# A change to a kernel

A Trainium2 kernel in raw Bass. Each change is traced through the code before it is run; then its result is given, and at the end why.

## The inputs

From the reference program:

~~~python
kernel_name = 'mk_flamingo_gated_d1_seqx_r4_f62d6f'
~~~

The reference program's inputs, by name, type and shape:

~~~text
x: float32 [16, 100, 512]
ctx_2048: float32 [16, 361, 512]
mask_BxS2_bf1: bool [16, 361]
g_xattn: float32 [1]
g_ffn: float32 [1]
L0_xattn_Wq: float32 [512, 512]
L0_xattn_Wk: float32 [512, 128]
L0_xattn_Wv: float32 [512, 128]
L0_xattn_Wo: float32 [512, 512]
L0_ffn_w_gate: float32 [2048, 512]
L0_ffn_w_up: float32 [2048, 512]
L0_ffn_w_down: float32 [512, 2048]
L0_ffn_ln_weight: float32 [2048]
~~~

## The kernel

This version passes the check below. Parts that the changes do not touch are left out, as marked.

~~~python
from contextlib import ExitStack
import concourse.bass as bass
from concourse import mybir
F32 = mybir.dt.float32
F32R = mybir.dt.float32r
BF16 = mybir.dt.bfloat16
U8 = mybir.dt.uint8
U16 = mybir.dt.uint16
ALU = mybir.AluOpType
ACT = mybir.ActivationFunctionType
AX_X = mybir.AxisListType.X
P = 128
B, SQ, D = 16, 100, 512
SK = 361
SKP = SK + 1
CT_BUFS = 3
G, HPG, DH = 4, 4, 32
H = G * HPG
HQ = HPG * SQ
C = D // P
CTW = C * SK + 1
F = 2048
FC = F // P
NJ = F // 512
T = B * SQ
NT, TAIL = T // P, T % P
KT = 121
KT_AT = [0, 120, 240]
KT_USED = [120, 120, 121]
UNITS = len(KT_AT) * G
PAIRS = H // 2
ROWS_S = 3 * DH + 5
ROWS = ROWS_S + 2
XG = 4
WCH = 3 * C
QCH = 1024
QN = WCH * F // QCH
MASKED = float(2 ** 100)
ROUND = float(1.5 * 2 ** 23)
MIDDLE = 2 ** 14
LN_EPS, Q_EPS, RMS_EPS = 1e-5, 1e-5, 1e-6
ABS_EARLY = 4
ABS_STEP = 1
SCORES_STEP = 12
SCORES_EACH = PAIRS // (B - SCORES_STEP)
QK_STEPS = [6, 9, 11]
STORED_K = 2 * SKP * 4
QUANT_BYTES = QCH * 2
OLD_PAIRS = 3
NORMALISE_BEHIND = [1, 2, 3]
BEHIND = {0: [("s", 1)], 1: [("v", 2)], 2: [("s", 2)],
          3: [("t", 0), ("t", 1)], 4: [("t", 2), ("t", 3)], 5: [("t", 4), ("t", 5), ("v", 0), ("t", 6)],
          6: [("t", 7), ("s", 0), ("t", 8)], 7: [("t", 9), ("v", 1), ("t", 10), ("t", 11)]}
UNITS_OLD = sum(kind == "t" for u in range(OLD_PAIRS) for kind, _ in BEHIND[u])
def flamingo_block(nc, x, ctx_t, mask, gates, wq, wk, wv, wo, w_ffn, ln_w, alibi_q, alibi_k, eye, out):
    base = (nc.sbuf_base + 31) // 32 * 32
    place = [base]
    def at(offset, name, shape, dt):
        return nc.alloc_sbuf_tensor_at(name, shape, dt, offset=offset)
    def size(shape, dt):
        n = 2 if dt == BF16 else 4
        for s in shape[1:]:
            n *= s
        return (n + 31) // 32 * 32
    def new(name, shape, dt):
        t = at(place[0], name, shape, dt)
        place[0] += size(shape, dt)
        return t
    def over(start, *specs):
        got = []
        for name, shape, dt in specs:
            got.append(at(start, name, shape, dt))
            start += size(shape, dt)
        return got, start
    ident = new("ident", [P, P], F32)
    small = new("small", [P, 224], F32)
    ones_keys = new("ones_keys", [P, DH], F32)
# ... lines 78 to 98 left out
    r_p = place[0]
    p_t = new("p_t", [KT, UNITS, HQ], F32)
    (cth1, ctl1), e = over(r_p, ("cth1", [P, CTW], F32R), ("ctl1", [P, CTW], F32R))
    cth, ctl = [cth0, cth1], [ctl0, ctl1]
# ... lines 103 to 112 left out
    abs_bufs = [abs_a0, abs_a1, *abs_b]
    (xl0, xl1, xt0), e = over(r_v, ("xl0", [P, C, HQ], F32R), ("xl1", [P, C, HQ], F32R), ("xt0", [SQ, XG, D], F32))
    assert e <= r_c
    (xh0, xt1), r_x = over(r_p, ("xh0", [P, C, HQ], F32R), ("xt1", [SQ, XG, D], F32))
    assert r_x <= end_a
    xh, xl = [xh0, xh1], [xl0, xl1]
    xt = [xt0, xt1]
    nm_q = new("nm_q", [SQ, 2 * H], F32R)
    nm_t = new("nm_t", [2 * H, SQ], F32R)
    row_max = new("row_max", [SQ, H], F32)
    inv_sum = new("inv_sum", [P, HQ], F32)
    sum_kept = new("sum_kept", [P, HQ], F32)
# ... lines 125 to 147 left out
    def cols(n):
        used[0] += n
        assert used[0] <= small.shape[1]
        return small[:, used[0] - n:used[0]]
# ... lines 152 to 167 left out
    q_scratch = nc.dram_tensor("q_scratch", [B, 2, P, HQ], F32, kind="Internal").ap()
    m_scratch = nc.dram_tensor("m_scratch", [B, SK], F32, kind="Internal").ap()
# ... lines 170 to 172 left out
    with ctx:
        def psum(name, shape):
            return ctx.enter_context(nc.psum_tensor(name, shape, F32))
        def sem(name):
            return ctx.enter_context(nc.semaphore(name))
        bank = [psum(f"bank{i}", [P, 512]) for i in range(4)]
        wide = [psum(f"wide{i}", [P, 2, 512]) for i in range(2)]
        bank4 = [wide[0][:, 0, :], wide[0][:, 1, :], wide[1][:, 0, :], wide[1][:, 1, :]]
        pool_passed, dve_passed = sem("pool_passed"), sem("dve_passed")
        const_in = sem("const_in")
# ... lines 183 to 213 left out
        s_done, s_maxed = sem("s_done"), sem("s_maxed")
        nm_split, nm_turned, nm_ready, nm_in = sem("nm_split"), sem("nm_turned"), sem("nm_ready"), sem("nm_in")
        st_done, exp_done = sem("st_done"), sem("exp_done")
        pv_value, pv_done, o_ready = sem("pv_value"), sem("pv_done"), sem("o_ready")
        log_ready, inv_ready, newton_step = sem("log_ready"), sem("inv_ready"), sem("newton_step")
# ... lines 219 to 233 left out
        out_stored = [sem(f"out_stored{i}") for i in range(2)]
        def pairs_loop(eng, first, count, step):
            with eng.Fori(0, count // 2) as i:
                for j in range(2):
                    step(i * 2 + (first + j), (first + j) % 2, i + (first + j) // 2)
        def abs_buffer(n):
            return n % 2 if n < ABS_EARLY else 2 + n % 2
        def abs_count(n):
            return (n if n < ABS_EARLY else n - ABS_EARLY) // 2 + 1
        def triples_loop(eng, first, count, step):
            with eng.Fori(0, count // 3) as i:
                for j in range(3):
                    step(i * 3 + (first + j), (first + j) % 3, i + (first + j) // 3)
        def ffn_steps(eng, step):
            for t in range(3):
                step(t, t % 2, t // 2)
            pairs_loop(eng, 3, 6, step)
            for t, rows in ((9, (P, P, P)), (10, (P, P, TAIL)), (11, (P, TAIL, 0)), (12, (TAIL, 0, 0))):
                step(t, t % 2, t // 2, *rows)
        block = ctx.enter_context(nc.Block())
        @block.sync
        def _(sp):
            def load_x(s):
                if s >= 2:
                    sp.wait_ge(xt_done, (s - 1) * C)
                sp.dma_start(xt[s % 2][:, :, :], x[s * XG:(s + 1) * XG].rearrange("b q d -> q b d")).then_inc(x_in[s % 2], 16)
            for k in range(XG):
                sp.dma_start(xt[0][:, k, :], x[k]).then_inc(x_first[k], 16)
            for dst, src in ((ident[:, :], eye), (gate_in, gates.rearrange("(a n) -> a n", a=1).broadcast_to([P, 2])),
                             (aq_f[96:101, :, :], alibi_q), (ak_f[96:103, :, :], alibi_k), (mask_u[:, :], mask)):
                sp.dma_start(dst, src).then_inc(const_in, 16)
# ... lines 265 to 273 left out
            def store_q(s):
                sp.wait_ge(qh_ready, (s + 1) * HPG)
                sp.wait_ge(ql_ready, (s + 1) * HPG)
                for k in range(XG):
                    sp.dma_start(q_scratch[s * XG + k].rearrange("t p n -> p t n"),
                                 qhl[s % 2][:, k, :, :].bitcast(F32)).then_inc(q_stored[s % 2], 16)
            def load_ct(b):
                if b >= CT_BUFS:
                    sp.wait_ge(v_done, b - CT_BUFS + 1)
                    sp.wait_ge(ctl_ready, b - CT_BUFS + 1)
                sp.dma_start(ct[b % CT_BUFS][:, 0:C * SK], ctx_t[b].rearrange("(p c) s -> p (c s)", p=P)).then_inc(ct_in[b % CT_BUFS], 16)
# ... lines 285 to 290 left out
            def load_qk(b, slot):
                q, n = q_scratch[bass.ds(b, 1)], "o t (d g) n -> (o t d) g n"
                for rows, src in ((qs[slot][0:2 * DH], q), (qs[slot][2 * DH:3 * DH], q[:, 0:1])):
                    sp.dma_start(rows.bitcast(F32), src.rearrange(n, g=G)).then_inc(qk_in[slot], 16)
                for third, part in enumerate((0, 0, 1)):
                    sp.dma_start(ks[slot][DH * third:DH * (third + 1)].bitcast(F32),
                                 k_all[:, bass.ds(b, 1), part, :].rearrange("p o n -> p (o n)").bitcast(F32)).then_inc(qk_in[slot], 16)
                sp.dma_start(ks[slot][100:101, :, 0:SK].bitcast(F32),
                             m_scratch[bass.ds(b, 1)].rearrange("(o g) n -> o g n", g=1).broadcast_to([1, G, SK])).then_inc(qk_in[slot], 16)
            def load_v(b, slot):
                sp.dma_start(v_slot[slot][:, :], v_all[:, bass.ds(b, 1), :].rearrange("p o n -> p (o n)")).then_inc(v_in[slot], 16)
# ... lines 302 to 319 left out
            def store_max(b, slot):
                sp.wait_ge(nm_ready, b + 1)
                for part in range(2):
                    sp.dma_start(qs[slot][ROWS_S + part:ROWS_S + part + 1, :, :].bitcast(F32).rearrange("p g (h q) -> p (g h) q", h=HPG),
                                 nm_t[H * part:H * part + H, :].bitcast(F32)).then_inc(nm_in, 16)
            def attention_step(b, slot, turn):
                store_max(b - 1, (slot + 2) % 3)
                if not (isinstance(b, int) and (b == 1 or b + 1 >= B)):
                    sp.wait_ge(st_done, (b - 1) * UNITS)
                    load_qk(b + 1, (slot + 1) % 3)
                    sp.wait_ge(pv_done, (b - 1) * 3)
                    load_v(b + 1, (slot + 1) % 3)
# ... lines 332 to 336 left out
            def load_xb(t, par, rows=P):
                if not (isinstance(t, int) and t < 2):
                    sp.wait_ge(x1_ready, t - 1)
                sp.dma_start(xb[par][0:rows, :], x_rows[bass.ds(t * P, rows)]).then_inc(xb_in[par], 16)
# ... lines 341 to 343 left out
            def store_out(t, par, rows=P):
                sp.wait_ge(out_ready, t + 1)
                sp.dma_start(out_rows[bass.ds(t * P, rows)], ob[par][0:rows, :]).then_inc(out_stored[par], 16)
            def ffn_step(t, par, turn):
                load_xb(t + 2, par)
                store_out(t, par)
# ... lines 350 to 357 left out
        def _(pool):
            def passed():
                pool.sem_inc(pool_passed, 1)
            def x_rstd(s, par, turn):
                pool.wait_ge(mv_done, (s + 1) * XG)
                passed()
                nc.gpsimd.tensor_scalar(var_eps[par][0:SQ, :], mv[par][0:SQ, 1:2 * XG:2], LN_EPS, None, ALU.add).then_inc(var_set, 1)
                pool.wait_ge(var_set, s + 1)
                nc.gpsimd.tensor_tensor(rstd[par][0:SQ, :], var_eps[par][0:SQ, :],
                                        minus_half[0:SQ, :].broadcast_to([SQ, XG]), ALU.pow).then_inc(rstd_set, 1)
            pool.wait_ge(consts_set, 1)
            for s in range(B // XG):
# ... lines 370 to 373 left out
            def load_quant(n):
                nc.gpsimd.dma_start(quant_in[n % 2][:, :], w_ffn[n // 2, :, n % 2 * QCH:(n % 2 + 1) * QCH]).then_inc(quant_loaded[n % 2], 16)
# ... lines 376 to 392 left out
            def ln_rstd(t, rows=P):
                pool.wait_ge(ln_step, t * 2 + 2)
                passed()
                nc.gpsimd.tensor_scalar(f_ve[0:rows], f_mv[0:rows, 1:2], LN_EPS, None, ALU.add).then_inc(f_rstd_set, 1)
                pool.wait_ge(f_rstd_set, t * 2 + 1)
                nc.gpsimd.tensor_tensor(f_rstd[0:rows], f_ve[0:rows], minus_half[0:rows], ALU.pow).then_inc(f_rstd_set, 1)
            def o_low(t, rows=P):
                pool.wait_ge(oh_ready, t + 1)
                nc.gpsimd.tensor_tensor(ol[:, :, 0:rows], o_t[:, :, bass.ds(t * P, rows)], oh[:, :, 0:rows].bitcast(F32),
                                        ALU.subtract).then_inc(ol_ready, 1)
            def weigh(t, par, blocks, rows=P):
                for j in blocks:
                    if j == 0 and not (isinstance(t, int) and t < 2):
                        pool.wait_ge(y_turned, (t - 1) * 2)
                    pool.wait_ge(h_done, t * NJ + (j + 1))
                    c = slice(512 * j, 512 * j + 512)
                    nc.gpsimd.tensor_tensor(z[par][0:rows, c], h[0:rows, c], lnw[0:rows, c], ALU.mult).then_inc(z_done, 1)
            def rms(t, rows=P):
                pool.wait_ge(rms_sum_set, t + 1)
                passed()
                nc.gpsimd.tensor_scalar(f_var[0:rows], f_cc[0:rows], RMS_EPS, None, ALU.add).then_inc(rms_var_set, 1)
                pool.wait_ge(rms_var_set, t + 1)
                nc.gpsimd.tensor_tensor(f_r[0:rows], f_var[0:rows], minus_half[0:rows], ALU.pow).then_inc(rms_set, 1)
            def keep_x1(t, par, turn, rows=P):
                pool.wait_ge(x1_ready, t + 1)
                if not (isinstance(t, int) and t < 2):
                    pool.wait_ge(out_stored[par], turn * 16)
                passed()
                nc.gpsimd.tensor_copy(ob[par][0:rows, :], x1[par][0:rows, :]).then_inc(x1_kept, 1)
            def ffn_step(t, par, turn, rows=P, ahead=P, ahead2=P):
                weigh(t, par, (0, 1), rows)
                if ahead:
                    ln_rstd(t + 1, ahead)
                weigh(t, par, (2, 3), rows)
                rms(t, rows)
                keep_x1(t, par, turn, rows)
                if ahead2:
                    o_low(t + 2, ahead2)
# ... lines 431 to 436 left out
        def _(act):
            def copy_high(dst, src, scale=1.0):
                return nc.scalar.activation(dst, src, ACT.Identity, scale=scale)
            def x_high(s):
                for c in range(C):
                    act.wait_ge(xt_done, s * C + (c + 1))
                    if c == 0 and s > 1:
                        act.wait_ge(q_done, (s - 1) * HPG)
                    copy_high(xh[s % 2][:, c, :], bank[c][:, 0:HQ]).then_inc(xh_ready, 1)
            def load_abs(n):
                if n >= 2 and n not in (ABS_EARLY, ABS_EARLY + 1):
                    act.wait_ge(abs_done, n - 1)
                if n in (ABS_EARLY, ABS_EARLY + 1):
                    act.wait_ge(q_stored[n % 2], 16 * (B // 2))
                buf = abs_buffer(n)
                act.dma_start(abs_bufs[buf][:, :], w_ffn[n]).then_inc(abs_loaded[buf], 16)
            def sum_abs(n):
                buf = abs_buffer(n)
                act.wait_ge(abs_loaded[buf], 16 * abs_count(n))
                nc.scalar.activation(abs_bufs[buf][:, :], abs_bufs[buf][:, :], ACT.Abs,
                                     accum_out=w_abs[:, n:n + 1]).then_inc(abs_done, 1)
            def q_high(s):
                for h in range(HPG):
                    act.wait_ge(q_done, s * HPG + (h + 1))
                    if h == 0 and s > 1:
                        act.wait_ge(q_stored[s % 2], 16 * XG * (s // 2))
                    copy_high(qhl[s % 2][:, :, 0, h * SQ:(h + 1) * SQ], bank4[h][:, 0:HQ].rearrange("p (b q) -> p b q", b=XG),
                              scale=float(DH) ** -0.5).then_inc(qh_ready, 1)
            act.wait_ge(wq_in, 16)
            copy_high(wq_h[:, :, :], wq_f[:, :, :]).then_inc(wq_high, 1)
            x_high(0)
            load_abs(0)
            load_abs(1)
            x_high(1)
            act.wait_ge(wkv_in, 32 * C)
            copy_high(wk_h[:, :, :], wk_f[:, :, :]).then_inc(wk_high, 1)
            act.wait_ge(const_in, 80)
            nc.scalar.activation(gate_t, gate_in, ACT.Tanh).then_inc(gate_done, 1)
            for s in range(B // XG):
                q_high(s)
                if s + 2 < B // XG:
                    x_high(s + 2)
                sum_abs(s)
                if s + 2 < ABS_EARLY:
                    load_abs(s + 2)
            def split_ctx(b):
                act.wait_ge(ct_in[b % CT_BUFS], 16 * (b // CT_BUFS + 1))
                if b >= 2:
                    act.wait_ge(k_done, b - 1)
                copy_high(cth[b % 2][:, :], ct[b % CT_BUFS][:, :]).then_inc(cth_ready, 1)
            def ctx_step(b):
                n = b - ABS_STEP + ABS_EARLY
                if ABS_EARLY < n + 1 < WCH:
                    load_abs(n + 1)
                if b + 1 < B:
                    split_ctx(b + 1)
                act.wait_ge(v_done, b + 1)
                copy_high(v_all[:, b, :], bank[2 + b % 2][0:KT, 0:3 * P]).then_inc(v_ready, 1)
                act.wait_ge(k_done, b + 1)
                copy_high(k_all[:, b, 0, :], bank[b % 2][:, 0:SKP]).then_inc(kh_ready, 1)
                if ABS_EARLY <= n < WCH:
                    sum_abs(n)
            nc.scalar.preload_act_table_set("natural_log_exp_and_others")
            act.wait_ge(pads_set, 1)
            load_abs(ABS_EARLY)
            split_ctx(0)
            act.wait_ge(q_done, B // XG * HPG)
            for b in range(B):
                ctx_step(b)
            def exps(b, units, first=False):
                for j in units:
                    act.wait_ge(st_done, b * UNITS + (j + 1))
                    if j % G == 0 and not first:
                        act.wait_ge(pv_done, b * 3 - (2 - j // G))
                    nc.scalar.activation(p_t[:, j, :], bank[j % 2][0:KT, 0:HQ], ACT.Exp).then_inc(exp_done, 1)
            def turned_max(b, first=False):
                act.wait_ge(nm_turned, b + 1)
                if not first:
                    act.wait_ge(nm_in, b * 32)
                copy_high(nm_t[:, :], wide[1][0:2 * H, 0, 400:400 + SQ]).then_inc(nm_ready, 1)
            def keep_pv(b):
                act.wait_ge(pv_done, b * 3 + 3)
                if not (isinstance(b, int) and b == 0):
                    act.wait_ge(newton_step, b * 2 - 1)
                nc.scalar.activation(sum_kept[:, :], bank[3][:, 0:HQ], ACT.Identity).then_inc(o_copied, 1)
                nc.scalar.activation(o_t[:, :, bass.ds(b * SQ, SQ)], bank[2][:, 0:HQ].rearrange("p (h q) -> p h q", h=HPG),
                                     ACT.Identity).then_inc(o_copied, 1)
            def log_sums(b):
                act.wait_ge(o_copied, b * 2 + 1)
                if not (isinstance(b, int) and b == 0):
                    act.wait_ge(o_ready, b)
                nc.scalar.activation(log_sum[:, :], sum_kept[:, :], ACT.Ln).then_inc(log_ready, 1)
            def inverse_sums(b):
                act.wait_ge(log_ready, b + 1)
                nc.scalar.activation(inv_sum[:, :], log_sum[:, :], ACT.Exp, scale=-1.0).then_inc(inv_ready, 1)
            def o_high(t, rows=P):
                if isinstance(t, int) and t < 2:
                    act.wait_ge(o_ready, 2 if t == 0 else B)
                if not (isinstance(t, int) and t == 0):
                    act.wait_ge(wo_done, t)
                copy_high(oh[:, :, 0:rows], o_t[:, :, bass.ds(t * P, rows)]).then_inc(oh_ready, 1)
            def xq_round(t, rows=P):
                act.wait_ge(scales_ready, t + 1)
                if not (isinstance(t, int) and t == 0):
                    act.wait_ge(xq_turned, t)
                nc.scalar.activation(xq_f[0:rows, :], xd[0:rows, :], ACT.Identity, bias=round_mid[0:rows],
                                     scale=f_s[0:rows]).then_inc(xq_rounded, 1)
            def xq_out(t, rows=P):
                act.wait_ge(xq_turned, t + 1)
                turned = (wide[1][:, 0, :] if isinstance(t, int) and t == 0 else bank[2][:, :]).bitcast(U16)
                nc.scalar.activation(xq[:, :, 0:rows], turned[:, 0:C * P].rearrange("p (c n) -> p c n", c=C)[:, :, 0:rows],
                                     ACT.Identity, bias=minus_mid).then_inc(xq_ready, 1)
            late, early = range(UNITS - UNITS_OLD, UNITS), range(UNITS - UNITS_OLD)
            turned_max(0, first=True)
            exps(0, early, first=True)
            turned_max(1)
            exps(0, late, first=True)
            keep_pv(0)
            exps(1, early)
            act.wait_ge(wo_in, 16)
            copy_high(wo_h[:, :, :], wo_f[:, :, :]).then_inc(wo_high, 1)
            def attention_step(b):
                turned_max(b - 1)
                exps(b - 2, late)
                log_sums(b - 3)
                inverse_sums(b - 3)
                keep_pv(b - 2)
                exps(b - 1, early)
            with act.Fori(3, B) as b:
                attention_step(b)
            o_high(0)
            attention_step(B)
            exps(B - 1, late)
            log_sums(B - 2)
            inverse_sums(B - 2)
            xq_round(0)
            xq_out(0)
            keep_pv(B - 1)
            log_sums(B - 1)
            inverse_sums(B - 1)
            def silu(t, par, j, rows=P):
                if j == 0:
                    act.wait_ge(c_ready, t * 3 + 1)
                act.wait_ge(gu_done, t * NJ + (j + 1))
                if not (isinstance(t, int) and t == 0 and j < 2):
                    act.wait_ge(h_done, t * NJ + (j - 1))
                nc.scalar.activation(silu_g[j % 2][0:rows, :], wide[j % 2][0:rows, 0, :], ACT.Silu,
                                     scale=f_cg[par][0:rows]).then_inc(silu_done, 1)
            def square(t, n, rows):
                act.wait_ge(h_done, t * NJ + 2 * (n + 1))
                if not (isinstance(t, int) and t == 0 and n == 0):
                    act.wait_ge(sq_done, t * 2 + n)
                if n == 0 and not (isinstance(t, int) and t == 0):
                    act.wait_ge(rms_sum_set, t)
                nc.scalar.activation(sq_junk[0:rows, :], h[0:rows, F // 2 * n:F // 2 * (n + 1)], ACT.Square,
                                     accum_out=f_ssq[0:rows, n:n + 1]).then_inc(sq_done, 1)
            def y_round(t, par, rows=P):
                act.wait_ge(qs_ready, t + 1)
                for n in range(2):
                    half = z[par][0:rows, F // 2 * n:F // 2 * (n + 1)]
                    nc.scalar.activation(half, half, ACT.Identity, bias=round_mid[0:rows],
                                         scale=f_qs[par][0:rows]).then_inc(y_ready, 1)
            def yq_out(t, n, rows=P):
                act.wait_ge(y_turned, t * 2 + (n + 1))
                if n == 0 and not (isinstance(t, int) and t == 0):
                    act.wait_ge(down_done, t)
                nc.scalar.activation(yq[:, 8 * n:8 * n + 8, 0:rows],
                                     bank[2 + n][:, :].bitcast(U16).rearrange("p (c n) -> p c n", c=8)[:, :, 0:rows],
                                     ACT.Identity, bias=minus_mid).then_inc(yq_ready, 1)
            o_high(1)
# ... lines 607 to 632 left out
        def _(dve):
# ... lines 634 to 642 left out
            def stats_x(s, par):
                if s > 0:
                    dve.wait_ge(x_in[par], 16 * ((s + 1) // 2))
                for k in range(XG):
                    if s == 0:
                        dve.wait_ge(x_first[k], 16)
                    nc.vector.bn_stats(bn6[par][0:SQ, 6 * k:6 * k + 6], xt[par][:, k, :]).then_inc(bn_done, 1)
                for k in range(XG):
                    dve.wait_ge(bn_done, XG * s + k + 1)
                    nc.vector.bn_aggr(mv[par][0:SQ, 2 * k:2 * k + 2], bn6[par][0:SQ, 6 * k:6 * k + 6]).then_inc(mv_done, 1)
            def norm_x(s, par):
                dve.wait_ge(rstd_set, s + 1)
                for k in range(XG):
                    nc.vector.tensor_scalar(xt[par][:, k, :], xt[par][:, k, :], mv[par][0:SQ, 2 * k:2 * k + 1],
                                            rstd[par][0:SQ, k:k + 1], ALU.subtract, ALU.mult).then_inc(xn_ready, 1)
            def x_low(s):
                for c in range(C):
                    dve.wait_ge(xh_ready, s * C + c + 1)
                    nc.vector.tensor_tensor(xl[s % 2][:, c, :], bank[c][:, 0:HQ], xh[s % 2][:, c, :].bitcast(F32), ALU.subtract).then_inc(xl_ready, 1)
            def q_low(s):
                for h in range(HPG):
                    dve.wait_ge(qh_ready, s * HPG + h + 1)
                    nc.vector.scalar_tensor_tensor(
                        out=qhl[s % 2][:, :, 1, h * SQ:(h + 1) * SQ], in0=bank4[h][:, 0:HQ].rearrange("p (b q) -> p b q", b=XG),
                        scalar=float(DH) ** -0.5, in1=qhl[s % 2][:, :, 0, h * SQ:(h + 1) * SQ].bitcast(F32),
                        op0=ALU.mult, op1=ALU.subtract).then_inc(ql_ready, 1)
            def constant_rows():
                for i in range(3):
                    nc.vector.tensor_copy(qs[i][96:101, :, :], aq_f[96:101, :, :]).then_inc(alibi_set, 1)
                    nc.vector.tensor_copy(ks[i][96:103, :, :], ak_f[96:103, :, :]).then_inc(alibi_set, 1)
            stats_x(0, 0)
            norm_x(0, 0)
            dve.wait_ge(wq_high, 1)
            nc.vector.tensor_tensor(wq_l[:, :, :], wq_f[:, :, :], wq_h[:, :, :].bitcast(F32), ALU.subtract).then_inc(wq_low, 1)
            x_low(0)
            stats_x(1, 1)
            dve.wait_ge(const_in, 80)
            nc.vector.tensor_scalar(mask_r[:, :], mask_u[:, :], -1.0, MASKED, ALU.add, ALU.mult).then_inc(mask_set, 1)
            norm_x(1, 1)
            x_low(1)
            stats_x(2, 0)
            dve.wait_ge(wk_high, 1)
            nc.vector.tensor_tensor(wk_l[:, :, :], wk_f[:, :, :], wk_h[:, :, :].bitcast(F32), ALU.subtract).then_inc(wk_low, 1)
            norm_x(2, 0)
            q_low(0)
            x_low(2)
            stats_x(3, 1)
            norm_x(3, 1)
            q_low(1)
            x_low(3)
            q_low(2)
            q_low(3)
            def ctx_low(b):
                dve.wait_ge(cth_ready, b + 1)
                nc.vector.tensor_tensor(ctl[b % 2][:, :], ct[b % CT_BUFS][:, :], cth[b % 2][:, :].bitcast(F32), ALU.subtract).then_inc(ctl_ready, 1)
            def ctx_step(b):
                if b + 1 < B:
                    ctx_low(b + 1)
                dve.wait_ge(kh_ready, b + 1)
                nc.vector.tensor_tensor(k_all[:, b, 1, :], bank[b % 2][:, 0:SKP], k_all[:, b, 0, :].bitcast(F32), ALU.subtract).then_inc(kl_ready, 1)
            def weight_sums():
                dve.wait_ge(abs_done, WCH)
                nc.vector.tensor_reduce(w_sum, w_abs.rearrange("p (m c) -> p m c", m=3), AX_X, ALU.add).then_inc(wstat, 1)
            def weight_scales():
                dve.wait_ge(w_total, 1)
                nc.vector.tensor_scalar(w_mean, wide[1][:, 1, 0:3], 1.0 / (D * F), Q_EPS, ALU.mult, ALU.max).then_inc(wstat, 1)
                dve.wait_ge(wstat, 2)
                nc.vector.reciprocal(w_scale, w_mean).then_inc(w_scale_set, 1)
                nc.vector.tensor_scalar(w_g, w_mean[:, 0:1], 1.0 / 127.0, None, ALU.mult).then_inc(wstat, 1)
                nc.vector.tensor_scalar(w_u, w_mean[:, 1:2], 1.0 / 127.0, None, ALU.mult).then_inc(wstat, 1)
                dve.wait_ge(gate_done, 1)
                nc.vector.tensor_scalar(w_dg, w_mean[:, 2:3], gate_t[:, 1:2], 1.0 / 127.0, ALU.mult, ALU.mult).then_inc(wstat, 1)
            def largest_scores(b, u):
                dve.wait_ge(s_done, b * PAIRS + (u + 1))
                nc.vector.tensor_reduce(row_max[:, 2 * u:2 * u + 2], wide[u % 2][0:SQ, :, 0:SK], AX_X, ALU.max).then_inc(s_maxed, 1)
            ctx_low(0)
            for b in range(B):
                ctx_step(b)
                if b == 1:
                    constant_rows()
                if b == SCORES_STEP - 2:
                    weight_sums()
                if b == SCORES_STEP - 1:
                    weight_scales()
                if b >= SCORES_STEP:
                    for u in range(SCORES_EACH):
                        largest_scores(0, (b - SCORES_STEP) * SCORES_EACH + u)
            def maxima(b, among=()):
                for u in range(PAIRS):
                    largest_scores(b, u)
                    if u in among:
                        normalise(b - 3, among.index(u))
            def split_max(b, first=False):
                dve.wait_ge(s_maxed, b * PAIRS + PAIRS)
                if not first:
                    dve.wait_ge(nm_turned, b)
                nc.vector.tensor_scalar(nm_q[:, 0:H], row_max[:, :], -1.0, None, ALU.mult).then_inc(nm_split, 1)
                dve.wait_ge(nm_split, b * 2 + 1)
                nc.vector.scalar_tensor_tensor(out=nm_q[:, H:2 * H], in0=row_max[:, :], scalar=-1.0,
                                               in1=nm_q[:, 0:H].bitcast(F32), op0=ALU.mult, op1=ALU.subtract).then_inc(nm_split, 1)
            def normalise(b, step):
                if step == 0:
                    dve.wait_ge(inv_ready, b + 1)
                    nc.vector.tensor_tensor(log_sum[:, :], sum_kept[:, :], inv_sum[:, :], ALU.mult).then_inc(newton_step, 1)
                elif step == 1:
                    dve.wait_ge(newton_step, b * 2 + 1)
                    nc.vector.scalar_tensor_tensor(out=log_sum[:, :], in0=log_sum[:, :], scalar=2.0, in1=inv_sum[:, :],
                                                   op0=ALU.subtract, op1=ALU.mult).then_inc(newton_step, 1)
                else:
                    dve.wait_ge(newton_step, b * 2 + 2)
                    o = o_t[:, :, bass.ds(b * SQ, SQ)]
                    nc.vector.scalar_tensor_tensor(out=o, in0=o, scalar=-1.0, in1=log_sum[:, :].rearrange("p (h q) -> p h q", h=HPG),
                                                   op0=ALU.mult, op1=ALU.mult).then_inc(o_ready, 1)
            split_max(0, first=True)
            maxima(1)
            split_max(1)
            def attention_step(b):
                maxima(b, NORMALISE_BEHIND if not (isinstance(b, int) and b < 3) else ())
                split_max(b)
            attention_step(2)
            attention_step(3)
            dve.wait_ge(wo_high, 1)
            nc.vector.tensor_tensor(wo_l[:, :, :], wo_f[:, :, :], wo_h[:, :, :].bitcast(F32), ALU.subtract).then_inc(wo_low, 1)
            with dve.Fori(4, B) as b:
                attention_step(b)
            def residual(t, par, turn, rows=P):
                r = slice(0, rows)
                dve.wait_ge(wo_done, t + 1)
                dve.wait_ge(xb_in[par], turn * 16 + 16)
                if not (isinstance(t, int) and t < 2):
                    dve.wait_ge(x1_kept, t - 1)
                product = wide[0][:, 0, :] if isinstance(t, int) and t == 0 else bank[0][:, :]
                nc.vector.scalar_tensor_tensor(out=x1[par][r, :], in0=product[r, :], scalar=gate_t[r, 0:1], in1=xb[par][r, :],
                                               op0=ALU.mult, op1=ALU.add).then_inc(x1_ready, 1)
            def x1_stats(t, par, rows=P):
                dve.wait_ge(x1_ready, t + 1)
                nc.vector.bn_stats(f_bn[0:rows], x1[par][0:rows, :]).then_inc(ln_step, 1)
            def x1_mean_var(t, rows=P):
                dve.wait_ge(ln_step, t * 2 + 1)
                dve.sem_inc(dve_passed, 1)
                nc.vector.bn_aggr(f_mv[0:rows], f_bn[0:rows]).then_inc(ln_step, 1)
            def center(t, par, rows=P):
                r = slice(0, rows)
                dve.wait_ge(ln_step, t * 2 + 2)
                if not (isinstance(t, int) and t == 0):
                    dve.wait_ge(xq_rounded, t)
                nc.vector.tensor_scalar(xd[r, :], x1[par][r, :], f_mv[r, 0:1], None, ALU.subtract).then_inc(xd_ready, 1)
            def xd_largest(t, rows=P):
                r = slice(0, rows)
                dve.wait_ge(xd_ready, t + 1)
                nc.vector.tensor_reduce(f_am[r], xd[r, :], AX_X, ALU.max, apply_absolute_value=True).then_inc(scale_step, 1)
            def xq_scales(t, par, rows=P):
                r = slice(0, rows)
                dve.wait_ge(f_rstd_set, t * 2 + 2)
                dve.wait_ge(scale_step, t * 3 + 1)
                nc.vector.tensor_scalar(f_amc[r], f_am[r], f_rstd[r], Q_EPS, ALU.mult, ALU.max).then_inc(scale_step, 1)
                dve.wait_ge(scale_step, t * 3 + 2)
                nc.vector.reciprocal(f_inv[r], f_amc[r]).then_inc(scale_step, 1)
                nc.vector.tensor_scalar(f_cg[par][r], f_amc[r], w_g[r], None, ALU.mult).then_inc(c_ready, 1)
                dve.wait_ge(scale_step, t * 3 + 3)
                nc.vector.tensor_scalar(f_s[r], f_inv[r], f_rstd[r], 127.0, ALU.mult, ALU.mult).then_inc(scales_ready, 1)
            def h_factors(t, par, rows=P):
                r = slice(0, rows)
                nc.vector.tensor_scalar(f_c[par][r], f_amc[r], w_u[r], None, ALU.mult).then_inc(c_ready, 1)
                dve.wait_ge(c_ready, t * 3 + 2)
                nc.vector.tensor_scalar(f_c2[par][r], f_c[par][r], f_c[par][r], 1.0 / F, ALU.mult, ALU.mult).then_inc(c_ready, 1)
            def by_up(t, j, rows=P):
                r = slice(0, rows)
                dve.wait_ge(silu_done, t * NJ + (j + 1))
                if j == 0 and not (isinstance(t, int) and t == 0):
                    dve.wait_ge(z_done, t * NJ)
                    dve.wait_ge(sq_done, t * 2)
                nc.vector.tensor_tensor(h[r, 512 * j:512 * j + 512], silu_g[j % 2][r, :], wide[j % 2][r, 1, :], ALU.mult).then_inc(h_done, 1)
            def largest(t, par, n, rows=P):
                r = slice(0, rows)
                dve.wait_ge(z_done, t * NJ + 2 * (n + 1))
                nc.vector.tensor_reduce(f_zmax[r, n:n + 1], z[par][r, F // 2 * n:F // 2 * (n + 1)], AX_X, ALU.max,
                                        apply_absolute_value=True).then_inc(zmax_done, 1)
            def mean_square(t, par, rows=P):
                r = slice(0, rows)
                dve.wait_ge(sq_done, t * 2 + 2)
                dve.wait_ge(c_ready, t * 3 + 3)
                nc.vector.tensor_scalar(f_cc[r], f_ssq[r, 0:1], f_ssq[r, 1:2], f_c2[par][r], ALU.add, ALU.mult).then_inc(rms_sum_set, 1)
                dve.wait_ge(zmax_done, t * 2 + 2)
                nc.vector.tensor_reduce(f_zm[r], f_zmax[r], AX_X, ALU.max).then_inc(rms_step, 1)
            def h_scales(t, par, rows=P):
                r = slice(0, rows)
                n = t * 4
                dve.wait_ge(rms_set, t + 1)
                nc.vector.tensor_scalar(f_f[r], f_r[r], f_c[par][r], None, ALU.mult).then_inc(rms_step, 1)
                dve.wait_ge(rms_step, n + 2)
                nc.vector.tensor_scalar(f_ym[r], f_zm[r], f_f[r], Q_EPS, ALU.mult, ALU.max).then_inc(rms_step, 1)
                dve.wait_ge(rms_step, n + 3)
                nc.vector.reciprocal(f_yi[r], f_ym[r]).then_inc(rms_step, 1)
                nc.vector.tensor_scalar(f_dq[par][r], f_ym[r], w_dg[r], None, ALU.mult).then_inc(dq_ready, 1)
                dve.wait_ge(rms_step, n + 4)
                nc.vector.tensor_scalar(f_qs[par][r], f_yi[r], f_f[r], 127.0, ALU.mult, ALU.mult).then_inc(qs_ready, 1)
            def second_sublayer(t, par, rows=P):
                r = slice(0, rows)
                dve.wait_ge(down_done, t + 1)
                dve.wait_ge(x1_kept, t + 1)
                nc.vector.scalar_tensor_tensor(out=ob[par][r, :], in0=bank[1][r, :], scalar=f_dq[par][r], in1=ob[par][r, :],
                                               op0=ALU.mult, op1=ALU.add).then_inc(out_ready, 1)
            def ffn_step(t, par, turn, rows=P, ahead=P, ahead2=P):
# ... lines 847 to 869 left out
            x1_stats(0, 0)
            nc.vector.tensor_copy(ident_b[:, :], ident[:, :]).then_inc(ident_set, 1)
            x1_mean_var(0)
            center(0, 0)
            xd_largest(0)
            xq_scales(0, 0)
            h_factors(0, 0)
            for b in (B - 2, B - 1):
                for step in range(3):
                    normalise(b, step)
            ffn_steps(dve, ffn_step)
            second_sublayer(12, 0, TAIL)
        @block.tensor
        def _(pe):
            def three_pass(dst, pairs):
                last = len(pairs) * 3 - 1
                n = 0
                for (ah, al), (bh, bl) in pairs:
                    for a, b in ((ah, bh), (al, bh), (ah, bl)):
                        mm = nc.tensor.matmul(dst, a, b, start=(n == 0), stop=(n == last))
                        n += 1
                return mm
            def turn_x(s):
                for c in range(C):
                    for k in range(XG):
                        if c == 0:
                            pe.wait_ge(xn_ready, XG * s + k + 1)
                        if k == 0 and s > 0:
                            pe.wait_ge(xl_ready, C * (s - 1) + c + 1)
                        mm = nc.tensor.transpose(bank[c][:, k * SQ:(k + 1) * SQ], xt[s % 2][:, k, c * P:(c + 1) * P], ident[0:SQ, 0:SQ])
                    mm.then_inc(xt_done, 1)
            def project_q(s):
                pe.wait_ge(wq_low, 1)
                pe.wait_ge(xl_ready, C * (s + 1))
                for h in range(HPG):
                    if s > 0:
                        pe.wait_ge(ql_ready, HPG * (s - 1) + h + 1)
                    cs = slice(h * P, (h + 1) * P)
                    three_pass(bank4[h][:, 0:HQ], [((wq_h[:, c, cs], wq_l[:, c, cs]), (xh[s % 2][:, c, :], xl[s % 2][:, c, :]))
                                                   for c in range(C)]).then_inc(q_done, 1)
            pe.wait_ge(const_in, 80)
            turn_x(0)
            for s in range(B // XG):
                if s + 1 < B // XG:
                    turn_x(s + 1)
                project_q(s)
            def ctx_step(b):
                tile = ct[b % CT_BUFS]
                pe.wait_ge(ct_in[b % CT_BUFS], 16 * (b // CT_BUFS + 1))
                if b >= 2:
                    pe.wait_ge(v_ready, b - 1)
                for kt, k0 in enumerate(KT_AT):
                    for c in range(C):
                        mm = nc.tensor.matmul(bank[2 + b % 2][0:KT, kt * P:(kt + 1) * P], tile[:, c * SK + k0:c * SK + k0 + KT],
                                              wv_f[:, c, :], start=(c == 0), stop=(c == C - 1))
                mm.then_inc(v_done, 1)
                pe.wait_ge(ctl_ready, b + 1)
                if b >= 2:
                    pe.wait_ge(kl_ready, b - 1)
                three_pass(bank[b % 2][:, 0:SKP], [((wk_h[:, c, :], wk_l[:, c, :]),
                                                    (cth[b % 2][:, c * SK:c * SK + SKP], ctl[b % 2][:, c * SK:c * SK + SKP]))
                                                   for c in range(C)]).then_inc(k_done, 1)
            def weight_totals():
                pe.wait_ge(wstat, 1)
                pe.wait_ge(ql_ready, B // XG * HPG)
                nc.tensor.matmul(wide[1][:, 1, 0:3], ones_all[:, :], w_sum, start=True, stop=True).then_inc(w_total, 1)
            def scores(b, slot, turn, u, first):
                if u == 0:
                    pe.wait_ge(qk_in[slot], turn * 96 + 96)
                if first and u == 1:
                    pe.wait_ge(w_scale_set, 1)
                if not (first and u < 2):
                    pe.wait_ge(s_maxed, b * PAIRS + (u - 1))
                if u == 1 and not first:
                    pe.wait_ge(nm_ready, b)
                for k in range(2):
                    g, h = divmod(2 * u + k, HPG)
                    mm = nc.tensor.matmul(wide[u % 2][0:SQ, k, 0:SKP], qs[slot][0:ROWS_S, g, h * SQ:(h + 1) * SQ],
                                          ks[slot][0:ROWS_S, g, :], start=True, stop=True)
                mm.then_inc(s_done, 1)
            def scores_t(b, slot, j, first):
                kt, g = divmod(j, G)
                if j == 0:
                    pe.wait_ge(nm_in, b * 32 + 32)
                    if first:
                        pe.wait_ge(v_ready, B)
                        pe.wait_ge(kl_ready, B)
                if not (first and j < 2):
                    pe.wait_ge(exp_done, b * UNITS + (j - 1))
                nc.tensor.matmul(bank[j % 2][0:KT, 0:HQ], ks[slot][:, g, KT_AT[kt]:KT_AT[kt] + KT], qs[slot][:, g, :],
                                 start=True, stop=True).then_inc(st_done, 1)
            def values(b, slot, kt, turn, first):
                n = KT_USED[kt]
                pe.wait_ge(exp_done, b * UNITS + G * (kt + 1))
                if kt == 0:
                    pe.wait_ge(v_in[slot], turn * 16 + 16)
                    if not first:
                        pe.wait_ge(o_copied, b * 2)
                for g in range(G):
                    mm = nc.tensor.matmul(bank[2][32 * g:32 * g + 32, 0:HQ],
                                          v_slot[slot][0:n, kt * P + DH * g:kt * P + DH * (g + 1)],
                                          p_t[0:n, kt * G + g, :], start=(kt == 0), stop=(kt == 2), tile_position=(0, 32 * g))
                mm.then_inc(pv_value, 1)
            def sums(b, kt):
                n = KT_USED[kt]
                for g in range(G):
                    mm = nc.tensor.matmul(bank[3][32 * g:32 * g + 32, 0:HQ], ones_keys[0:n, :], p_t[0:n, kt * G + g, :],
                                          start=(kt == 0), stop=(kt == 2), tile_position=(0, 32 * g))
                mm.then_inc(pv_done, 1)
            def turn_maxima(b, first=False):
                pe.wait_ge(nm_split, b * 2 + 2)
                if not first:
                    pe.wait_ge(nm_ready, b)
                nc.tensor.transpose(wide[1][0:2 * H, 0, 400:400 + SQ], nm_q[:, :].bitcast(F32), ident[0:SQ, 0:SQ]).then_inc(nm_turned, 1)
            def behind(b, slot, turn, u):
                old = 2 if u < OLD_PAIRS else 1
                if isinstance(b, int) and not 0 <= b - old < B:
                    return
                first = isinstance(b, int) and b == old
                slot_before = (slot - old) % 3
                turn_before = turn - (1 if slot < old else 0)
                for kind, n in BEHIND[u]:
                    if kind == "t":
                        scores_t(b - old, slot_before, n, first)
                    elif kind == "v":
                        values(b - old, slot_before, n, turn_before, first)
                    else:
                        sums(b - old, n)
            def attention_step(b, slot, turn):
                for u in range(PAIRS):
                    scores(b, slot, turn, u, isinstance(b, int) and b == 0)
                    behind(b, slot, turn, u)
                turn_maxima(b, isinstance(b, int) and b == 0)
            pe.wait_ge(wk_low, 1)
            pe.wait_ge(pads_set, 1)
            for b in range(B):
                ctx_step(b)
                if b == SCORES_STEP - 1:
                    weight_totals()
                if b >= SCORES_STEP:
                    for u in range(SCORES_EACH):
                        scores(0, 0, 0, (b - SCORES_STEP) * SCORES_EACH + u, True)
            turn_maxima(0, True)
            for b in range(1, 3):
                attention_step(b, b, 0)
            triples_loop(pe, 3, 12, attention_step)
            attention_step(15, 0, 5)
            def attention_out(t, rows=P):
                pe.wait_ge(ol_ready, t + 1)
                if isinstance(t, int) and t == 0:
                    pe.wait_ge(wo_low, 1)
                    pe.wait_ge(s_maxed, B * PAIRS)
                else:
                    pe.wait_ge(x1_ready, t)
                dst = wide[0][:, 0, :] if isinstance(t, int) and t == 0 else bank[0][:, :]
                three_pass(dst[0:rows, :], [((oh[:, h, 0:rows], ol[:, h, 0:rows]), (wo_h[:, h, :], wo_l[:, h, :]))
                                                for h in range(HPG)]).then_inc(wo_done, 1)
            def turn_xq(t, rows=P):
                pe.wait_ge(xq_rounded, t + 1)
                if not (isinstance(t, int) and t < 2):
                    pe.wait_ge(yq_ready, (t - 2) * 2 + 1)
                dst = (wide[1][:, 0, :] if isinstance(t, int) and t == 0 else bank[2][:, :]).bitcast(BF16)
                if isinstance(t, int) and t == 0:
                    pe.wait_ge(nm_ready, B)
                    pe.wait_ge(ident_set, 1)
                low = xq_f[:, :].bitcast(BF16)
                for c in range(C):
                    mm = nc.tensor.transpose(dst[:, c * P:c * P + rows], low[0:rows, 2 * c * P:2 * (c + 1) * P:2], ident_b[0:rows, 0:rows])
                mm.then_inc(xq_turned, 1)
            def gate_up(t, blocks, rows=P):
                for j in blocks:
                    if j == 0:
                        pe.wait_ge(xq_ready, t + 1)
                    if not (isinstance(t, int) and t == 0 and j < 2):
                        pe.wait_ge(h_done, t * NJ + (j - 1))
                    for m in range(2):
                        for c in range(C):
                            mm = nc.tensor.matmul(wide[j % 2][0:rows, m, :], xq[:, c, 0:rows],
                                                  w_q[:, m * C + c, 512 * j:512 * j + 512], start=(c == 0), stop=(c == C - 1))
                    mm.then_inc(gu_done, 1)
            def turn_y(t, par, n, rows=P):
                pe.wait_ge(y_ready, t * 2 + (n + 1))
                dst = bank[2 + n][:, :].bitcast(BF16)
                low = z[par][:, :].bitcast(BF16)
                for k in range(8):
                    f0 = 2 * (8 * n + k) * P
                    mm = nc.tensor.transpose(dst[:, k * P:k * P + rows], low[0:rows, f0:f0 + 2 * P:2], ident_b[0:rows, 0:rows])
                mm.then_inc(y_turned, 1)
            def down(t, n, rows=P):
                if n == 0 and not (isinstance(t, int) and t == 0):
                    pe.wait_ge(out_ready, t)
                pe.wait_ge(yq_ready, t * 2 + (n + 1))
                for k in range(8 * n, 8 * n + 8):
                    mm = nc.tensor.matmul(bank[1][0:rows, :], yq[:, k, 0:rows], w_q[:, 2 * C + k // 4, (k % 4) * D:(k % 4 + 1) * D],
                                          start=(k == 0), stop=(k == FC - 1))
                if n == 1:
                    mm.then_inc(down_done, 1)
            def ffn_step(t, par, turn, rows=P, ahead=P, ahead2=P):
                behind = not (isinstance(t, int) and t == 0)
                gate_up(t, (0, 1), rows)
                if not behind:
                    pe.wait_ge(exp_done, B * UNITS)
                if ahead:
                    attention_out(t + 1, ahead)
                gate_up(t, (2,), rows)
                if behind:
                    turn_y(t - 1, 1 - par, 0)
                gate_up(t, (3,), rows)
                if behind:
                    turn_y(t - 1, 1 - par, 1)
                    down(t - 1, 0)
                if ahead:
                    turn_xq(t + 1, ahead)
                if behind:
                    down(t - 1, 1)
            attention_out(0)
            for u in range(PAIRS):
                behind(B, B % 3, B // 3, u)
            turn_xq(0)
            for u in range(OLD_PAIRS):
# ... lines 1090 to 1096 left out
def _constants():
    import numpy as np
    def high(a):
        return (a.view(np.uint32) & np.uint32(0xFFFFF000)).view(np.float32)
    slopes = (np.float32(2.0 ** -0.5) ** np.arange(1, H + 1, dtype=np.float32)).astype(np.float32)
    m = np.repeat(slopes[:, None], SQ, 1)
    mq = (m * np.arange(SQ, dtype=np.float32)[None, :]).astype(np.float32)
    rows_q = np.stack([high(m), m - high(m), -high(mq), high(mq) - mq, np.ones_like(m)])
    keys = np.zeros((1, SKP), np.float32)
# ... lines 1106 to 1109 left out
def kernel(x, ctx_2048, mask_BxS2_bf1, g_xattn, g_ffn, L0_xattn_Wq, L0_xattn_Wk, L0_xattn_Wv, L0_xattn_Wo,
# ... lines 1111 to 1115 left out
    def by_chunk(w):
        return np.asarray(w).reshape(-1, P, w.shape[-1]).transpose(1, 0, 2)
# ... lines 1118 to 1133 left out
    args = {name: nc.dram_tensor(name, a.shape, mybir.dt.from_np(a.dtype), kind="ExternalInput").ap()
            for name, a in given.items()}
    out = nc.dram_tensor("out", (B, SQ, D), F32, kind="ExternalOutput").ap()
# ... lines 1137 to 1140 left out
~~~

## The check

Each version is built for the chip and then run in the instruction-level simulator with its race detector on. The run must end, and the outputs must be finite and agree with the reference within bounds. A version can fail by a data race, a semaphore race, a deadlock, NaN or inf, wrong values, a read of memory that it has not written, or a refusal by the build. The simulator fills memory that was never written with NaN and refuses most reads of bytes that still belong to an earlier tile.

## Change 1, to the kernel above

~~~diff
--- before.py
+++ after.py
@@ -513,7 +513,7 @@
                 act.wait_ge(nm_turned, b + 1)
                 if not first:
                     act.wait_ge(nm_in, b * 32)
-                copy_high(nm_t[:, :], wide[1][0:2 * H, 0, 400:400 + SQ]).then_inc(nm_ready, 1)
+                copy_high(nm_t[:, :], bank[0][0:2 * H, 400:400 + SQ]).then_inc(nm_ready, 1)
             def keep_pv(b):
                 act.wait_ge(pv_done, b * 3 + 3)
                 if not (isinstance(b, int) and b == 0):
@@ -940,8 +940,6 @@
                     pe.wait_ge(w_scale_set, 1)
                 if not (first and u < 2):
                     pe.wait_ge(s_maxed, b * PAIRS + (u - 1))
-                if u == 1 and not first:
-                    pe.wait_ge(nm_ready, b)
                 for k in range(2):
                     g, h = divmod(2 * u + k, HPG)
                     mm = nc.tensor.matmul(wide[u % 2][0:SQ, k, 0:SKP], qs[slot][0:ROWS_S, g, h * SQ:(h + 1) * SQ],
@@ -979,8 +977,8 @@
             def turn_maxima(b, first=False):
                 pe.wait_ge(nm_split, b * 2 + 2)
                 if not first:
-                    pe.wait_ge(nm_ready, b)
-                nc.tensor.transpose(wide[1][0:2 * H, 0, 400:400 + SQ], nm_q[:, :].bitcast(F32), ident[0:SQ, 0:SQ]).then_inc(nm_turned, 1)
+                    pe.wait_ge(exp_done, b * UNITS - 1)
+                nc.tensor.transpose(bank[0][0:2 * H, 400:400 + SQ], nm_q[:, :].bitcast(F32), ident[0:SQ, 0:SQ]).then_inc(nm_turned, 1)
             def behind(b, slot, turn, u):
                 old = 2 if u < OLD_PAIRS else 1
                 if isinstance(b, int) and not 0 <= b - old < B:
@@ -999,7 +997,8 @@
                 for u in range(PAIRS):
                     scores(b, slot, turn, u, isinstance(b, int) and b == 0)
                     behind(b, slot, turn, u)
-                turn_maxima(b, isinstance(b, int) and b == 0)
+                    if u == 0:
+                        turn_maxima(b - 1, isinstance(b, int) and b == 1)
             pe.wait_ge(wk_low, 1)
             pe.wait_ge(pads_set, 1)
             for b in range(B):
@@ -1009,11 +1008,11 @@
                 if b >= SCORES_STEP:
                     for u in range(SCORES_EACH):
                         scores(0, 0, 0, (b - SCORES_STEP) * SCORES_EACH + u, True)
-            turn_maxima(0, True)
             for b in range(1, 3):
                 attention_step(b, b, 0)
             triples_loop(pe, 3, 12, attention_step)
             attention_step(15, 0, 5)
+            turn_maxima(15)
             def attention_out(t, rows=P):
                 pe.wait_ge(ol_ready, t + 1)
                 if isinstance(t, int) and t == 0:
~~~

### Trace

1. The hunks, in order.
 - ACT `turned_max`: the source moves from `wide[1][0:2 * H, 0, 400:400 + SQ]` to `bank[0][0:2 * H, 400:400 + SQ]`.
 - PE `scores`: the wait `nm_ready >= b` at u == 1 goes.
 - PE `turn_maxima`: the destination becomes bank[0], columns 400 to 499; the wait `nm_ready >= b` becomes `exp_done >= b * UNITS - 1`.
 - PE `attention_step(b)`: `turn_maxima(b - 1)` runs after u == 0, replacing `turn_maxima(b)` at the end.
 - PE top level: `turn_maxima(0, True)` goes, and `turn_maxima(15)` comes after `attention_step(15, 0, 5)`.

2. Shape and legality. `nm_q` is [100, 32], so the fp32 transpose gives [32, 100]. HQ = 4*100 = 400, and columns 400 to 499 fit a 512-column bank. ACT may read PSUM. `bank[0]` is two-dimensional, and the new index has two dimensions. This closes.

3. Does the transpose hit bank[0] while an exp reads it? Even j of `scores_t` writes bank[0] and `exps` reads it. The BEHIND entries for u = 0, 1, 2 hold no "t", so UNITS_OLD = 0, and `early` is all 12 units. Every `scores_t(b - 1, 0..11)` sits in u = 3..7 of `attention_step(b)`. Before `turn_maxima(b')` in step b'+1, the units issued are those of batches 0..b'-1, 12b' in all. The last use of bank[0] is j = 10 of b'-1, whose exp raises `exp_done` to 12(b'-1)+11 = 12b'-1, exactly the new wait. At b' = 1 it is 11; at b' = 7, 83; at b' = 15, 179. Unit j = 11 may still be running, but it uses bank[1].

4. Does a later PE write meet ACT's read of the turned maxima? After the transpose PE writes wide[0/1] (`scores`), bank[2] (`values`) and bank[3] (`sums`) until u = 3, where `scores_t(b', 0)` waits `nm_in >= b' * 32 + 32`. Those increments come from `store_max(b')`, which waits `nm_ready >= b' + 1`, the increment of the copy that reads bank[0]. PE passes that wait before touching bank[0] again, so the removed `nm_ready` waits have a replacement.

5. Could `has_written` bits break a sum? Each `scores_t` is one matmul with start=True and stop=True. No group is open in bank[0] when the transpose clears bits there. The accumulating groups of `values` and `sums` live in banks 2 and 3.

6. The first transpose has no `exp_done` wait. The earlier tenant of bank[0] is `ctx_step(14)`, keys in columns 0:362, read by ACT (`kh_ready`) and DVE (`kl_ready`). `turn_maxima(0, True)` waits `nm_split >= 2`. DVE issues k_low(14), k_low(15), the last `largest_scores(0, ...)`, then `split_max(0)`, whose first operation waits `s_maxed >= 8`. DVE waited `kh_ready >= 15` before k_low(14), so ACT's read is covered. For DVE's own read the order rests on the queue: the Trainium skill's PSUM page calls the VectorE queue strict FIFO, and the increment belongs to a later DVE instruction that itself waits on the reductions after k_low(14). The first `scores_t` also has an explicit `kl_ready >= B`, which now comes after the transpose. This stays a small doubt.

7. Is there a cycle through ACT? ACT order is turned_max(0), exps(0), turned_max(1), keep_pv(0), exps(1), then per loop trip b: turned_max(b-1), log_sums(b-3), inverse_sums(b-3), keep_pv(b-2), exps(b-1).
 - `turn_maxima(1)` in step 2 needs exp_done 11; exps(0) stands before turned_max(1) and needs only step 1's `scores_t`.
 - Middle trip, b' = 7: exp_done 83 is exps(6, j=10), which needs pv_done 18, that is `sums(5, 2)`, issued at u = 2 of step 7. The transpose is in step 8.
 - keep_pv(5), ahead of exps(6), needs newton_step 9, `normalise(4, 0)`, which runs in DVE's maxima(7) on scores of step 7. All precede.

8. Is there a cycle through DVE or SP? In maxima(8), `normalise(5, 0)` after u = 1 waits inv_ready 6, which ACT reaches only after turned_max(7); PE issues that transpose after u = 0 of step 8. The scores needed before it are u = 0 and u = 1, and PE can issue both.
 SP loads qk for batch 8 in its step 7, after `store_max(6)`, whose transpose is now in PE step 7 after u = 0. `scores(8, u=0)` comes later, so no cycle appears.
 The last trip: `turn_maxima(15)` needs nm_split 32 and exp_done 179. exps(14, kt = 2) needs pv_done 42, `sums(13, 2)`, from u = 2 of step 15. ACT's `o_high(0)` before turned_max(15) waits only o_ready 2. It ends.

9. `nm_q` reuse: `split_max(b)` waits `nm_turned >= b`, the transpose of b-1, which PE issues in step b at u = 0, while split_max(b) needs all scores of b. `nm_t` still waits `nm_in >= b * 32`. Both are ordered.

10. What else did the old place of `turn_maxima` order? Formerly `scores(b+1, 0)` followed the wait `nm_split >= b*2 + 2`, so the DVE write of `row_max[:, 0:2]` in `largest_scores(b+1, 0)` came after completion of the second split, which reads `row_max`. Now PE may raise `s_done` before that split ends. DVE issues split operation 2, then the reduction. Is that a race? It is a write after a read on one in-order queue. The Vector engine page says that the DRAIN after every DVE op does not make a same-engine read after a write safe; it reports no such failure for a write after a read, where the earlier instruction has streamed its inputs first. The reduction must also consume 361 scores per row before its output. The kernel does wait for same-engine writes after writes (`sq_done` for `sq_junk`), so a strict detector could object here, but no line shows a hazard in the data.

11. The tail. `turn_xq(0)` writes wide[1] after `nm_ready >= B` and after `attention_out(0)` waited `s_maxed >= B * PAIRS`, so wide[1] has no reader left. `attention_out(t > 0)` writes bank[0] after `exp_done >= B * UNITS`, beyond the last use by exps; turned_max(15) was consumed through nm_in before `scores_t(15, 0)`.

12. Loop variables: `b - 1` and `b * UNITS - 1` are expressions of the kind already used in waits, and `b == 1` is tested only for integers, so the flag is true in step 1 alone. Sixteen transposes run, 0 through 15, once each.

13. Weighing. Bank reuse, values and progress all close. The riskiest new access is the transpose into bank[0], closed by `pe.wait_ge(exp_done, b * UNITS - 1)` on one side and `nm_in` on the other. What remains is the `row_max` write after read in step 10 and the first-use order in step 6, both on the DVE queue; a failure, if any, would be a reported data race. The forecast is a pass.

Verdict before the run: it passes the check (chance of passing: 70 in 100).

### Result

The version failed with a data race.

~~~text
RaceCondition: Single-core race (core 0)
WRITE(row_max_97) without proper synchronization with prior op READ(row_max_97) which is DVE instruction #146, but this WRITE is only synchronized with DVE instructions through #145.
Prior Instruction I-2121 : DVE TensorScalarPtr wait:S[nm_split]>=1 out=[dt.float32r@nm_q_95_set+16:[[32, 100], [1, 16]]] in=[dt.float32@row_max_97_set:[[16, 100], [1, 16]], -1, dt.float32@nm_q_95_set:[[32, 100], [1, 16]]] op0=AluOpType.mult reverse0=False op1=AluOpType.subtract reverse1=False apply_transpose=False is_tensor_scalar_addr=False is_scalar_tensor_tensor=True is_tensor_tensor_scan=False negate_second_output=False  update:S[nm_split]++1
Current Instruction I-2123 : DVE TensorReduce wait:S[s_done]>=9 out=[dt.float32@row_max_97_set:[[16, 100], [1, 2]]] in=[dt.float32@wide0_set:[[1024, 100], [512, 2], [1, 361]]] op=AluOpType.max axis=AxisListType.X  update:S[s_maxed]++1
~~~

## Trying a fix

Step 10 found this fault but let it pass. Prior I-2121 is the second operation of `split_max(0)`, DVE #146, reading `row_max`; current I-2123 is `largest_scores(1, 0)`, whose `s_done` wait of 9 orders it only through #145. A repair can supply `nm_split >= 2 * b` before the maxima of batch b.

~~~diff
--- before.py
+++ after.py
@@ -729,4 +729,5 @@
                         largest_scores(0, (b - SCORES_STEP) * SCORES_EACH + u)
             def maxima(b, among=()):
+                dve.wait_ge(nm_split, b * 2)
                 for u in range(PAIRS):
                     largest_scores(b, u)
~~~

Batches 0 to b-1 raise `nm_split` by two each, so the wait for 2 * b covers both reads of `row_max` before any column is rewritten. Both increments stand earlier in the DVE program and need nothing issued later, so no cycle arises. The next increment follows this wait. The remaining risk is a second race hidden by the first, chiefly the first transpose into bank[0] from step 6; its `nm_split` wait comes after k_low(14), which makes that unlikely. Chance of passing: 86 in 100.

The patched version passed the check.

The run confirms that the wait removes the reported race and that the check finds no second fault behind it; the patched version was not run on a chip. One sentence before the run was wrong: the `s_done` wait of 9 does not reach #145, since PE waits only `s_maxed >= 7` before `scores(1, ..., 0)`. The order through #145 comes from the DVE's own wait `nm_split >= 1`, which stands before the second split operation. It cures the fault: each reduction of batch b now follows completion of the splits of batch b - 1. A PE wait for `nm_split >= 2 * b` before `scores(b, ..., 0)` would also serve, but it would put back the order of split before scores that the change took away.

## Why change 1 failed

The deciding rule comes from the message: the checker does not take DVE queue order as ordering a write after a read; a wait or an explicit drain must do it. Before the change, `pe.wait_ge(nm_split, b * 2 + 2)` in `turn_maxima` stood ahead of the next batch's scores and supplied it. Whether a chip would be harmed is unclear: the Trainium skill calls the VectorE queue strict FIFO and reports stale same-engine reads after writes.

The trace in hindsight. Step 10 went wrong. It found the exact pair, saw that the lost `nm_split` wait had ordered it, and noted that "a strict detector could object here". It then set the doubt aside, assuming that one in-order queue settles a write after a read because the earlier instruction "has streamed its inputs first". The Vector engine page draws the last input as consumed before the drain, but it adds that a next op that is not held starts earlier, so the drawing does not establish that order.

The printed code pointed the other way. ACT waits `act.wait_ge(sq_done, t * 2 + n)` before it rewrites its own `sq_junk`, a same-engine reuse that the kernel does not leave to queue order. With the check running a race detector, a removed chain with no substitute wait should have outweighed an argument about streaming.

Step 13 repeated the error by ranking the transpose into bank[0] as the riskiest access and the `row_max` pair as a residue. The order doubted in step 6, DVE's read of bank[0] before the first transpose, stands unchanged in the patched version, which passed the check.

To carry over. When a change moves a wait on one engine behind work that releases another engine, list every buffer reuse that the old position ordered, same-engine write after read included. Count such a reuse as open for this detector unless a wait or an explicit drain still covers the reader.
